# A change to a kernel

A Trainium2 kernel in raw Bass. Each change is traced through the code before it is run; then its result is given, and at the end why.

## The inputs

From the reference program:

~~~python
kernel_name = 'mk_flamingo_gated_d2_seqx_r8_1cd242'
~~~

The reference program's inputs, by name, type and shape:

~~~text
x: float32 [32, 128, 128]
ctx_1024: float32 [32, 77, 128]
g_xattn: float32 [2]
g_ffn: float32 [2]
L0_xattn_wq: float32 [128, 1024]
L0_xattn_wk: float32 [128, 1024]
L0_xattn_wv: float32 [128, 1024]
L0_xattn_wo: float32 [1024, 128]
L0_xattn_bo: float32 [128]
L0_xattn_w1: float32 [128, 512]
L0_xattn_b1: float32 [512]
L0_xattn_w2: float32 [512, 128]
L0_xattn_b2: float32 [128]
L0_xattn_ln1_g: float32 [128]
L0_xattn_ln1_b: float32 [128]
L0_xattn_ln2_g: float32 [128]
L0_xattn_ln2_b: float32 [128]
L0_ffn_gate_w: float32 [64, 128]
L0_ffn_gate_bias: float32 [64]
L0_ffn_Wg: float32 [64, 88, 128]
L0_ffn_Wu: float32 [64, 88, 128]
L0_ffn_Wd: float32 [64, 128, 88]
L0_ffn_Sg: float32 [176, 128]
L0_ffn_Su: float32 [176, 128]
L0_ffn_Sd: float32 [128, 176]
L1_xattn_Wq: float32 [32, 128]
L1_xattn_bq: float32 [32]
L1_xattn_Wk: float32 [32, 128]
L1_xattn_bk: float32 [32]
L1_xattn_Wv: float32 [128, 128]
L1_xattn_bv: float32 [128]
L1_ffn_scale: float32 [128]
L1_ffn_gate_w: float32 [16, 128]
L1_ffn_gate_b: float32 [16]
L1_ffn_mlp1_w: float32 [16, 256, 128]
L1_ffn_mlp1_b: float32 [16, 256]
L1_ffn_mlp2_w: float32 [16, 128, 128]
L1_ffn_mlp2_b: float32 [16, 128]
~~~

## The kernel

This version passes the check below. Parts that the changes do not touch are left out, as marked.

~~~python
import math
from contextlib import ExitStack
import numpy as np
import concourse.bass as bass
from concourse import mybir
F32 = mybir.dt.float32
BF16 = mybir.dt.bfloat16
I32 = mybir.dt.int32
U32 = mybir.dt.uint32
ALU = mybir.AluOpType
ACT = mybir.ActivationFunctionType
AX_X = mybir.AxisListType.X
P = 128
D = 128
B = 32
NC_CTX = 77
H, DH = 16, 64
INNER = H * DH
MLP = 512
E, NG, EI = 64, 8, 88
TOPK, TOPG = 8, 4
E1, K1 = 16, 4
QK = 32
EPS = 1e-5
CHUNKS = 2
TC = B // CHUNKS
G = 4
GC = TC // G
SLOTS = TC * P * TOPK // P + E
SS = SLOTS // G
ROW = D + E
BIG = 65536.0
GONE = -1e30
LIMIT, ALPHA = 7.0, 1.702
V_LN1G, V_LN1B, V_LN2G, V_LN2B, V_B1, V_SCALE, V_BM1 = 0, 1, 2, 3, 4, 8, 9
V_BQ, V_BK, V_GATES, V_END = 25, 26, 27, 31
R_LN1G, R_LN1B, R_BO, R_B2, R_BV, R_GBIAS, R_GB1, R_END = 0, 128, 256, 384, 512, 640, 704, 720
C_ID, C_UP, C_STEP, C_SLOT, C_HOT = 0, 128, 256, 272, 274
class Steps:
    def __init__(self, sem, eng):
        self.sem, self.eng, self.base, self.k = sem, eng, 0, 0
    def done(self, ins):
        ins.then_inc(self.sem, 1)
        self.k += 1
    def wait(self):
        self.eng.wait_ge(self.sem, self.base + self.k)
    def step(self, ins):
        self.done(ins)
        self.wait()
    def loop(self, lo, hi, body, per):
        start = self.base + self.k
        with self.eng.Fori(lo, hi) as i:
            self.base, self.k = (i - lo) * per + start, 0
            body(i)
            assert self.k == per, self.k
        self.base, self.k = start + (hi - lo) * per, 0
def build(nc, a):
    one = lambda i: bass.ds(i, 1)
    ctx = ExitStack()
    with ctx:
        def sb(name, shape, dt=F32):
            return ctx.enter_context(nc.sbuf_tensor("sb_" + name, shape, dt))
        def sem(name):
            return ctx.enter_context(nc.semaphore(name))
        X = sb("X", [P, B, D])
        Yf = sb("Y", [P, B * D])
        Y = Yf[:, :].rearrange("p (b d) -> p b d", b=B)
        XR = sb("XR", [P, TC, ROW])
        WGU = sb("WGU", [P, E, 2 * EI])
        RW_ = sb("RW", [P, E * D])
        WD = RW_[0:EI, :].rearrange("p (e d) -> p e d", e=E)
        CTX = RW_[0:NC_CTX, 0:B * D].rearrange("p (b d) -> p b d", b=B)
        WVT = RW_[0:DH, B * D:B * D + H * D].rearrange("p (h d) -> p h d", h=H)
        WO = RW_[0:DH, B * D + H * D:B * D + 2 * H * D].rearrange("p (h d) -> p h d", h=H)
        AW = sb("AW", [P, 4096])
        WQ, WK = AW[:, 0:1024], AW[:, 1024:2048]
        WH = AW[:, 2048:4096].rearrange("p (h d) -> p h d", h=H)
# ... lines 78 to 81 left out
        VEC = sb("VEC", [P, V_END])
        ROWS = sb("ROWS", [P, R_END])
        CON = sb("CON", [P, C_HOT])
        TG = sb("TG", [P, 4])
        GWT = sb("GWT", [P, E])
        SGW = sb("SGW", [P, 4, EI])
        SDW = sb("SDW", [EI, 2, D])
        UPB = sb("UPB", [P, P], BF16)
        ONB = sb("ONB", [P, P], BF16)
        SELB = sb("SELB", [P, TC, E], BF16)
        CSB = sb("CSB", [P, TC, E], BF16)
        POS = sb("POS", [P, B * TOPK], U32)
        TE = sb("TE", [P, CHUNKS, 2], I32)
        TER = sb("TER", [1, CHUNKS * SLOTS], I32)
        ZT = sb("ZT", [P, G * D])
        BS = sb("BS", [P, TC, 6])
        BSC = sb("BSC", [P, TC, 6])
        ST = sb("ST", [P, 7, TC])
        BSX = sb("BSX", [P, TC, 6])
        STX = sb("STX", [P, 3, TC])
        STC = sb("STC", [NC_CTX, 2, TC])
        N2 = sb("N2", [P, 2 * H])
        RN = sb("RN", [P, 2 * H])
        NT = sb("NT", [P, 4, E])
        PAUSE = sb("PAUSE", [P, 1])
        PS = ctx.enter_context(nc.psum_tensor("PS", [P, 8, 512], F32))
        ID = CON[:, C_ID:C_ID + P]
        SQQ, SQK, QN, KN, QT, PB, GB = (A1[:, 1024 * i:1024 * (i + 1)] for i in range(7))
        ZC, VN = RT5[0:NC_CTX, 1024:1024 + D], RT5[0:NC_CTX, 1152:1152 + D]
        QNT, KNT = RT5[:, 1280:1280 + D], RT5[:, 1408:1408 + NC_CTX]
        ZERO = RT5[:, 0:ROW]
        HT = A1[:, 0:2048].rearrange("p (c n) -> p c n", c=4)
        XT = A1[:, 2048:2560]
        TMP = A1[:, 2560:3072]
        SIL = A1[0:EI, 3072:4096].rearrange("p (c n) -> p c n", c=2)
        SHH = A1[0:EI, 4096:5120].rearrange("p (c n) -> p c n", c=2)
        RS, RC, RA, RB, RK = (RT5[:, 1024 * i:1024 * (i + 1)] for i in range(5))
        XB = [A1[:, 768 * i:768 * (i + 1)].rearrange("p (t n) -> p t n", t=G) for i in range(4)]
        EXT = A1[:, 3072:3584]
        ESI = A1[:, 3584:3584 + G * EI].rearrange("p (t n) -> p t n", t=G)
        EH = A1[:, 4096:4096 + G * EI].rearrange("p (t n) -> p t n", t=G)
        EHT = [A1[0:EI, 4608 + 512 * i:5120 + 512 * i] for i in range(2)]
        YB = [A1[:, 5632 + 512 * i:6144 + 512 * i].rearrange("p (t n) -> p t n", t=G) for i in range(2)]
        W1E = RT5[:, 0:2048].rearrange("p (e n) -> p e n", e=E1)
        W2E = RT5[:, 2048:4096].rearrange("p (e n) -> p e n", e=E1)
        LW = RT5[:, 4096:5120]
        WQT, WKT, WVT1, GW1 = LW[:, 0:32], LW[:, 32:64], LW[:, 64:192], LW[:, 192:208]
        B2S = LW[0:48, 208:336]
        HOT = XR[:, :, :].rearrange("p t n -> p (t n)")[:, 0:E1 * P // 2].bitcast(BF16)
        HOTF = AW[:, 0:2048]
        GBUF = [Yf[:, 1024 * i:1024 * (i + 1)] for i in range(4)]
        CG = AW[0:NC_CTX, 0:512].rearrange("p (t n) -> p t n", t=G)
        CT = AW[:, 512:512 + G * NC_CTX]
        KP = AW[0:QK, 1024:1024 + G * NC_CTX]
        VP = AW[0:NC_CTX, 1536:2048].rearrange("p (t n) -> p t n", t=G)
        QP = AW[0:QK, 2048:2560]
        ZS = AW[0:NC_CTX, 2560:3072]
        HM = [A1[:, 512 * i:512 * (i + 1)] for i in range(2)]
        SG = [A1[:, 1024 + 512 * i:1536 + 512 * i] for i in range(2)]
        XTL = A1[:, 2048:2560]
        SX = [A1[:, 3072 + 512 * i:3584 + 512 * i] for i in range(2)]
        AT = A1[:, 4096:4608]
        RED = A1[:, 6656:6656 + D]
        LB = WGU[:, :, :].rearrange("p e n -> p (e n)")
        TT, ZB = LB[:, 0:2048], LB[:, 2048:4096]
        RTF = LB[0:48, 4096:6144]
        RTB = LB[:, 6144:7168].bitcast(BF16)
        GL, GO = (LB[:, 7168 + 320 * i:7488 + 320 * i].rearrange("p (t e) -> p t e", t=TC) for i in range(2))
        GM8 = LB[:, 7808:7936].rearrange("p (t e) -> p t e", t=TC)
        GD, GSA, GSB, GSEL = (LB[:, 7936 + 256 * i:8192 + 256 * i] for i in range(4))
        R48 = LB[:, 8960:9728].rearrange("p (t j e) -> p t j e", t=TC, j=3)
        HIB = LB[:, 9728:9856].bitcast(BF16).rearrange("p (t e) -> p t e", t=TC)
        GSUM = LB[:, 9856:9856 + TC]
        xs = [nc.dram_tensor(f"sorted_rows{c}", [SLOTS * P, ROW], F32).ap() for c in range(CHUNKS)]
        ys = [nc.dram_tensor(f"sorted_out{c}", [SLOTS * P, D], F32).ap() for c in range(CHUNKS)]
        te_d = nc.dram_tensor("slot_experts", [CHUNKS, SLOTS], I32).ap()
# ... lines 158 to 175 left out
        e_ld = [sem(f"ex_load{i}") for i in range(4)]
        e_t, e_te, e_gu, e_si, e_h, e_ht, e_hte, e_y, e_ye = (sem("ex_" + n) for n in (
            "xT", "xT_out", "gu", "silu", "h", "hT", "hT_out", "y", "y_out"))
        e_st = [sem(f"ex_store{i}") for i in range(2)]
        l_g = [sem(f"l2_gather{i}") for i in range(4)]
# ... lines 181 to 189 left out
        def bank(n, k=1, p0=0, p1=P):
            return PS[p0:p1, n:n + k, :].rearrange("p a n -> p (a n)")
        gu_bank = [PS[:, 1 + 2 * u:3 + 2 * u, :].rearrange("p a (c n) -> p (a c) n", c=2) for u in range(2)]
        def chunk_tiles(c):
            return c * TC, (c + 1) * TC
        def slot_experts(eng, c, i):
            return nc.values_load_multi_w_load_instructions(
                TER[0:1, bass.ds(i * G + c * SLOTS, G)], engines=[eng.engine], min_val=0, max_val=E - 1,
                skip_runtime_bounds_check_because="the table holds the lesser of a count and E - 1")[1]
        NGR = B // G
        def t3(x, n=G):
            return x.rearrange("p (t e) -> p t e", t=n)
        def layer2_act(act):
            def attention(c):
                lo, hi = c * GC, (c + 1) * GC
                def projections(g):
                    act.wait_ge(n_t, g + 1)
                    nc.scalar.activation(XTL, bank(0), ACT.Copy).then_inc(n_te, 1)
                    act.wait_ge(n_ct, g + 1)
                    nc.scalar.activation(CT, bank(1)[:, 0:G * NC_CTX], ACT.Copy).then_inc(n_cte, 1)
                    act.wait_ge(n_q, g + 1)
                    nc.scalar.activation(QP, bank(2, 1, 0, QK), ACT.Identity,
                                         bias=VEC[0:QK, V_BQ:V_BQ + 1]).then_inc(n_qe, 1)
                    act.wait_ge(n_kv, g + 1)
                    nc.scalar.activation(KP, bank(3, 1, 0, QK)[:, 0:G * NC_CTX], ACT.Identity,
                                         bias=VEC[0:QK, V_BK:V_BK + 1]).then_inc(n_kpe, 1)
                def scores(g):
                    act.wait_ge(n_s, g + 1)
                    nc.scalar.activation(ZS, bank(5, 1, 0, NC_CTX), ACT.Tanh,
                                         scale=0.5 / math.sqrt(QK)).then_inc(n_se, 1)
# ... lines 220 to 224 left out
            def route(c):
                for i in range(GC):
                    act.wait_ge(n_t2, c * GC + i + 1)
                    nc.scalar.activation(TT[:, i * 512:(i + 1) * 512], bank(i), ACT.Identity,
                                         scale=VEC[:, V_SCALE:V_SCALE + 1]).then_inc(n_t2e, 1)
                act.wait_ge(n_d, c + 1)
                nc.scalar.activation(GSA, GD, ACT.Silu)
                nc.scalar.activation(GSB, GD, ACT.Silu, scale=-1.0).then_inc(n_de, 1)
                for i in range(GC):
                    act.wait_ge(n_rt, c * GC + i + 1)
                    nc.scalar.activation(RTF[:, i * 512:(i + 1) * 512], bank(i, 1, 0, 48), ACT.Copy)
                    nc.scalar.activation(RTB[0:48, i * 512:(i + 1) * 512], bank(i, 1, 0, 48), ACT.Copy).then_inc(n_rte, 1)
            def experts(c):
                lo, hi = c * GC, (c + 1) * GC
                def sums(g):
                    act.wait_ge(l_y, g * E1 + (E1 + 2))
                    nc.scalar.activation(AT, PS[:, one(g % 2 + 4), :].rearrange("p a n -> p (a n)"),
                                         ACT.Copy).then_inc(n_acce, 1)
                def group(g, first=False):
                    for e in range(E1):
                        act.wait_ge(l_hm, g * E1 + (e + 3))
                        act.wait_ge(l_sx, g * E1 + (e + 1))
                        nc.scalar.activation(SG[e % 2], HM[e % 2], ACT.Silu, scale=ALPHA).then_inc(l_sg, 1)
                        if e == 1 and not first:
                            sums(g - 1)
                group(lo, True)
# ... lines 251 to 258 left out
        def layer2_dve(dve, S, bn, tile_stats, add_rows, add_to_x):
# ... lines 260 to 264 left out
                def z(g):
                    for t in range(G):
                        i = (g - lo) * G + t
                        ins = v.tensor_scalar(ZT[:, t * D:(t + 1) * D], X[:, g * G + t, :], mean[:, one(i)],
                                              rstd[:, one(i)], ALU.subtract, ALU.mult)
                    ins.then_inc(n_z, 1)
                def values(g):
                    dve.wait_ge(n_kv, g + 1)
                    v.tensor_tensor(VP, bank(4, 1, 0, NC_CTX).rearrange("p (t n) -> p t n", t=G),
                                    ROWS[0:NC_CTX, R_BV:R_BV + D].unsqueeze(1).to_broadcast([NC_CTX, G, D]),
                                    ALU.add).then_inc(n_vpe, 1)
                def sigmoid(g):
                    dve.wait_ge(n_se, g + 1)
                    v.tensor_scalar(ZS, ZS, 0.5, 0.5, ALU.mult, ALU.add).then_inc(n_sh, 1)
                def x(g):
                    dve.wait_ge(n_o, g + 1)
                    tiles = bass.ds(g * G, G)
                    v.scalar_tensor_tensor(X[:, tiles, :], t3(bank(6)), TG[:, 2:3], X[:, tiles, :], ALU.mult,
                                           ALU.add).then_inc(n_x, 1)
                    dve.wait_ge(n_x, g + 1)
                    bn(X, BS, ([(g - lo) * G + t for t in range(G)], [g * G + t for t in range(G)]))
# ... lines 286 to 289 left out
                def body(g):
                    sigmoid(g)
                    dve.wait_ge(n_t, g + 2)
                    z(g + 2)
                    x(g)
                    values(g + 1)
# ... lines 296 to 305 left out
                def z(g):
                    for t in range(G):
                        i = (g - lo) * G + t
                        ins = v.tensor_scalar(t3(ZB, TC)[:, i, :], X[:, g * G + t, :], mean[:, one(i)],
                                              both[:, one(i)], ALU.subtract, ALU.mult)
                    ins.then_inc(n_z2, 1)
# ... lines 312 to 350 left out
            def experts(c):
                lo, hi = c * GC, (c + 1) * GC
                def x(g):
                    dve.wait_ge(n_f, g + 1)
                    tiles = bass.ds(g * G, G)
                    v.scalar_tensor_tensor(X[:, tiles, :], t3(bank(7)), TG[:, 3:4], X[:, tiles, :], ALU.mult, ALU.add).then_inc(l_fin, 1)
                def group(g, first=False):
                    for e in range(E1 + 2):
# ... lines 359 to 363 left out
                        if e >= 2:
# ... lines 365 to 368 left out
                            v.scalar_tensor_tensor(SX[k % 2], SG[k % 2], (LIMIT + 1.0) / ALPHA, bank(2 + k % 2),
                                                   ALU.mult, ALU.mult).then_inc(l_sx, 1)
                        if e == 5 and not first:
                            x(g - 1)
                        if c + 1 < CHUNKS and e >= 6 and e < 18:
# ... lines 374 to 389 left out
            for i in range(2):
                dve.wait_ge(e_st[i], 16 * (SS // 2) * CHUNKS)
            S.done(v.memset(RTB, 0.0))
            S.done(v.memset(GL[:, :, E1:E1 + 4], GONE))
# ... lines 394 to 397 left out
        def layer2_pe(pe):
            mm = nc.tensor.matmul
            def attention(c):
                lo, hi = c * GC, (c + 1) * GC
                def projections(g, first=False):
# ... lines 403 to 414 left out
                    mm(bank(3, 1, 0, QK)[:, 0:G * NC_CTX], WKT, CT, start=True, stop=True)
                    if not first:
                        pe.wait_ge(n_vpe, g)
                    for t in range(G):
# ... lines 419 to 421 left out
                def scores(g):
                    pe.wait_ge(n_qe, g + 1)
                    pe.wait_ge(n_kpe, g + 1)
                    for t in range(G):
                        ins = mm(PS[0:NC_CTX, 5, t * P:(t + 1) * P], KP[:, t * NC_CTX:(t + 1) * NC_CTX],
                                 QP[:, t * P:(t + 1) * P], start=True, stop=True)
                    ins.then_inc(n_s, 1)
                def out(g):
                    pe.wait_ge(n_sh, g + 1)
                    pe.wait_ge(n_vpe, g + 1)
                    for t in range(G):
                        ins = mm(PS[:, 6, t * D:(t + 1) * D], ZS[:, t * P:(t + 1) * P], VP[:, t, :],
                                 start=True, stop=True)
                    ins.then_inc(n_o, 1)
# ... lines 436 to 459 left out
            def experts(c):
                lo, hi = c * GC, (c + 1) * GC
                def acc(g):
                    return PS[:, one(g % 2 + 4), :].rearrange("p a n -> p (a n)")
                def cols(x, g):
                    return x[:, bass.ds((g - lo) * 512, 512)]
                def sums(g):
                    pe.wait_ge(n_acce, g + 1)
                    for t in range(G):
                        ins = nc.tensor.transpose(PS[:, 7, t * P:(t + 1) * P], AT[:, t * P:(t + 1) * P], ID)
                    ins.then_inc(n_f, 1)
                def group(g, first=False):
                    for e in range(E1 + 3):
# ... lines 473 to 482 left out
                        if e >= 3:
                            k = e - 3
                            pe.wait_ge(l_sx, g * E1 + (k + 3))
                            mm(acc(g), W2E[:, k, :], SX[k % 2], start=False, stop=(k == E1 - 1)).then_inc(l_y, 1)
                        if e == 2 and not first:
                            sums(g - 1)
                pe.wait_ge(n_rte, hi)
# ... lines 490 to 501 left out
        def _(sp):
# ... lines 503 to 526 left out
            def rows_of(t, step):
                return t[bass.ds(step * (G * P), G * P), :].rearrange("(p t) n -> p t n", p=P)
            for c in range(CHUNKS):
                o = c * SS
                for i in range(2):
                    sp.wait_ge(p_sc[i], 16 * TOPK * (TC // 2) * (c + 1))
                def load(i, r):
                    sp.dma_start(XB[r][:, :, :], rows_of(xs[c], i)).then_inc(e_ld[r], 16)
                def store(i, r):
                    sp.wait_ge(e_ye, o + i + 1)
                    sp.dma_start(rows_of(ys[c], i), YB[r % 2][:, :, :]).then_inc(e_st[r % 2], 16)
                if c == 0:
                    sp.wait_ge(r_x, B // G)
                for i in range(4):
                    if c:
                        sp.wait_ge(e_h, o - 4 + i + 2)
                    load(i, i)
                with sp.Fori(0, SS // 4 - 1) as q:
                    for r in range(4):
                        sp.wait_ge(e_h, q * 4 + (o + r + 2))
                        load(q * 4 + (r + 4), r)
                        store(q * 4 + r, r)
                for r in range(4):
                    store(SS - 4 + r, r)
            sp.wait_ge(l_dve, 1)
            sp.dma_start(CG[:, :, :], a["ctx"][:, 0:G, :]).then_inc(l_cg, 16)
# ... lines 553 to 562 left out
        def _(pool):
            def rows(c):
                if c:
                    for i in range(2):
                        pool.wait_ge(p_sc[i], 16 * TOPK * (TC // 2) * c)
                with pool.Fori(c * GC, (c + 1) * GC) as g:
                    pool.wait_ge(r_z, g + 1)
                    dst = XR[:, bass.ds(g * G - c * TC, G), 0:D]
                    nc.gpsimd.tensor_copy(dst, ZT[:, :].rearrange("p (t d) -> p t d", t=G)).then_inc(r_zc, 1)
# ... lines 572 to 589 left out
            def gather(c):
                lo, hi = chunk_tiles(c)
                for i in range(2):
                    pool.wait_ge(e_st[i], 16 * (SS // 2) * (c + 1))
                for b in range(lo, hi):
                    r = b % 4
# ... lines 596 to 608 left out
        def _(act):
            S = Steps(astep, act)
            act.wait_ge(ld_c, 48)
            nc.scalar.activation(TG[:], VEC[:, V_GATES:V_GATES + 4], ACT.Tanh).then_inc(gates, 1)
            for i in range(4):
                act.wait_ge(wh_mm, i + 1)
                nc.scalar.activation(AW[:, 2048 + 512 * i:2560 + 512 * i], bank(1 + i), ACT.Copy).then_inc(wh_ok, 1)
            def attention(c):
                lo, hi = chunk_tiles(c)
                def qk_in(b):
                    act.wait_ge(a_t, b + 1)
                    nc.scalar.activation(QNT, PS[:, 0, 0:P], ACT.Identity,
                                         bias=VEC[:, V_LN1B:V_LN1B + 1], scale=VEC[:, V_LN1G:V_LN1G + 1])
                    nc.scalar.activation(KNT, PS[:, 0, P:P + NC_CTX], ACT.Identity,
                                         bias=VEC[:, V_LN1B:V_LN1B + 1],
                                         scale=VEC[:, V_LN1G:V_LN1G + 1]).then_inc(a_qk, 1)
                def q_sq(b):
                    act.wait_ge(a_q, b + 1)
                    nc.scalar.activation(SQQ, bank(1, 2), ACT.Square).then_inc(a_sq, 1)
                def k_sq(b):
                    act.wait_ge(a_k, b + 1)
                    nc.scalar.activation(SQK[0:NC_CTX, :], bank(3, 2, 0, NC_CTX), ACT.Square).then_inc(a_sq, 1)
                def roots(b, j):
                    act.wait_ge(a_n2, b * 2 + (1 + j))
                    h = slice(j * H, (j + 1) * H)
                    nc.scalar.activation(RN[:, h], N2[:, h], ACT.Sqrt).then_inc(a_rt, 1)
                def out2(ready, done, dst, b):
                    act.wait_ge(ready, b + 1)
                    nc.scalar.activation(dst, bank(5, 2), ACT.Copy).then_inc(done, 1)
                def g_out(b, j):
                    act.wait_ge(a_g, b * 2 + (1 + j))
                    nc.scalar.activation(GB[:, 512 * j:512 * (j + 1)], bank(5 + j), ACT.Copy).then_inc(a_ge, 1)
                qk_in(lo)
                q_sq(lo)
# ... lines 643 to 659 left out
            def mlp(c):
                lo, hi = c * GC, (c + 1) * GC
                def z_out(g):
                    act.wait_ge(m_t, g + 1)
                    nc.scalar.activation(XT, bank(0), ACT.Identity, bias=VEC[:, V_LN2B:V_LN2B + 1],
                                         scale=VEC[:, V_LN2G:V_LN2G + 1]).then_inc(m_te, 1)
                def gelu(g):
                    for n in range(4):
                        act.wait_ge(m_h, g * 4 + (n + 1))
                        nc.scalar.activation(HT[:, n, :], bank(1 + n), ACT.Gelu,
                                             bias=VEC[:, V_B1 + n:V_B1 + n + 1]).then_inc(m_he, 1)
                z_out(lo)
                gelu(lo)
                with act.Fori(lo, hi - 1) as g:
                    z_out(g + 1)
                    gelu(g + 1)
            def route(c):
                lo, hi = c * GC, (c + 1) * GC
                def z_out(g):
                    act.wait_ge(r_t, g + 1)
                    nc.scalar.activation(XT, bank(0), ACT.Copy).then_inc(r_te, 1)
                def silus(g):
                    for n in range(2):
                        act.wait_ge(r_gu, g * 2 + (n + 1))
                        nc.scalar.activation(SIL[:, n, :], bank(1 + 2 * n, 1, 0, EI), ACT.Silu).then_inc(r_si, 1)
                z_out(lo)
                silus(lo)
                with act.Fori(lo, hi - 1) as g:
                    z_out(g + 1)
                    silus(g + 1)
                act.wait_ge(r_le, (c + 1) * GC)
                nc.scalar.activation(RS, RS, ACT.Sigmoid).then_inc(t_s, 1)
                act.wait_ge(t_rank, c + 1)
                nc.scalar.activation(RA, bank(5, 2), ACT.Copy)
                nc.scalar.activation(NT[:, 1, :], bank(7)[:, 0:E], ACT.Copy).then_inc(t_rout, 1)
            def experts(c):
                o = c * SS
                def x_out(i):
                    act.wait_ge(e_t, o + i + 1)
                    nc.scalar.activation(EXT, bank(0), ACT.Copy).then_inc(e_te, 1)
                def silu(i, u):
                    act.wait_ge(e_gu, o + i + 1)
                    act.wait_ge(e_h, o + i + 1)
                    nc.scalar.activation(ESI, gu_bank[u][:, :, 0:EI], ACT.Silu).then_inc(e_si, 1)
                def y_out(i, u, first=False):
                    act.wait_ge(e_y, o + i + 1)
                    if not first:
                        act.wait_ge(e_st[u], i * 8 + (16 * (o // 2) - 8 * u))
                    nc.scalar.activation(YB[u][:, :, :].rearrange("p t n -> p (t n)"), bank(6 + u),
                                         ACT.Copy).then_inc(e_ye, 1)
                x_out(0)
                silu(0, 0)
                x_out(1)
                silu(1, 1)
                x_out(2)
                def body(i, r, first=False):
                    x_out(i + 2)
                    silu(i + 1, (r + 1) % 2)
                    y_out(i - 1, (r - 1) % 2, first)
                body(1, 1, c == 0)
                body(2, 2, c == 0)
                if c == 0:
                    act.wait_ge(t_rw, CHUNKS)
                    for dst, name in ((W1E, "w1e"), (W2E, "w2e"), (WQT, "wqT1"), (WKT, "wkT1"), (WVT1, "wvT1"),
                                      (GW1, "gw1"), (B2S, "b2s")):
                        act.dma_start(dst, a[name]).then_inc(ld_l, 16)
                    act.dma_start(HOTF, a["hot"]).then_inc(ld_hot, 16)
                with act.Fori(0, (SS - 8) // 4) as q:
                    for r in range(4):
                        body(q * 4 + (3 + r), 3 + r)
                i = 3 + (SS - 8)
                while i + 2 < SS:
                    body(i, i % 4)
                    i += 1
                silu(SS - 1, 1)
                y_out(SS - 3, 1)
                y_out(SS - 2, 0)
                y_out(SS - 1, 1)
            for c in range(CHUNKS):
                attention(c)
                mlp(c)
                route(c)
            for c in range(CHUNKS):
                experts(c)
            layer2_act(act)
        @block.vector
        def _(dve):
            v = nc.vector
            S = Steps(dstep, dve)
            v.memset(ZERO, 0.0)
            S.done(v.memset(N2[:], 1.0))
            S.done(v.memset(ONB[:], 1.0))
            S.done(v.memset(NT[:, 3, :], 1.0))
            dve.wait_ge(ld_c, 48)
            v.tensor_copy(UPB[:], CON[:, C_UP:C_UP + P]).then_inc(cbf, 1)
            dve.sem_inc(a_y, 1)
            dve.sem_inc(m_x, 1)
            dve.wait_ge(ld_x[0], 32)
            dve.wait_ge(gates, 1)
            def rsqrt(dst, src, tmp):
                S.step(v.tensor_scalar(tmp.bitcast(I32), src.bitcast(I32), 1, None, ALU.logical_shift_right))
                S.step(v.tensor_scalar(dst.bitcast(I32), tmp.bitcast(I32), -1, 0x5F3759DF, ALU.mult, ALU.add))
                for _ in range(3):
                    S.step(v.scalar_tensor_tensor(tmp, dst, -0.5, dst, ALU.mult, ALU.mult))
                    S.step(v.tensor_tensor(tmp, tmp, src, ALU.mult))
                    S.step(v.scalar_tensor_tensor(dst, tmp, 1.5, dst, ALU.add, ALU.mult))
            def norms(stats, mean, inv, work, twice=False):
                f = lambda k: stats[:, :, k]
                n = 2 if twice else 1
                w, t = work[:, 0:2], work[:, 2:4]
                S.done(v.tensor_tensor(mean, f(1), f(4), ALU.add))
                S.done(v.tensor_tensor(t[:, 0], f(1), f(4), ALU.subtract))
                S.step(v.tensor_tensor(w[:, 1], f(2), f(5), ALU.add))
                S.done(v.tensor_scalar(mean, mean, 0.5, None, ALU.mult))
                S.step(v.scalar_tensor_tensor(t[:, 0], t[:, 0], 0.25, t[:, 0], ALU.mult, ALU.mult))
                S.step(v.scalar_tensor_tensor(w[:, 1], w[:, 1], 1.0 / D, t[:, 0], ALU.mult, ALU.add))
                S.step(v.tensor_scalar(w[:, 0], w[:, 1], EPS, None, ALU.add))
                if twice:
                    S.step(v.scalar_tensor_tensor(w[:, 1], w[:, 0], EPS, w[:, 1], ALU.mult, ALU.add))
                rsqrt(inv[:, 0:n], w[:, 0:n], t[:, 0:n])
            def bn(src, dst, places):
                v.memset(PAUSE[:], 0.0)
                for i, j in zip(*places):
                    ins = v.bn_stats(dst[:, i, :], src[:, j, :])
                S.done(ins)
            mean, rstd = ST[:, 0, :], ST[:, 1, :]
            k = slice(0, NC_CTX)
            def tile_stats(tiles, rms=False):
                S.wait()
                norms(BS[:, tiles, :], mean[:, tiles], ST[:, 1:3, tiles], ST[:, 3:7, tiles], rms)
            def first_stats():
                def four(q):
                    for j in range(G):
                        v.bn_stats(BSX[:, q * G + j, :], X[:, q * G + j, :])
                        ins = v.bn_stats(BSC[k, q * G + j, :], CTX[:, q * G + j, :])
                    S.done(ins)
                S.loop(0, TC // G, four, 1)
            def attention_stats():
                S.wait()
                norms(BSX, STX[:, 0, :], STX[:, 1:3, :], ST[:, 3:7, :], True)
                norms(BSC[k], STC[:, 0, :], STC[:, 1:2, :], ST[k, 3:7, :])
            def attention(c):
# ... lines 802 to 804 left out
                def z(b):
                    i = b - lo
                    v.tensor_scalar(ZT[:, 0:D], X[:, b, :], meanx[:, one(i)], bothx[:, one(i)], ALU.subtract, ALU.mult)
                    v.tensor_scalar(ZC, CTX[:, b, :], meanc[:, one(i)], rstdc[:, one(i)],
                                    ALU.subtract, ALU.mult).then_inc(a_z, 1)
                def next_z(b):
                    dve.wait_ge(a_t, b)
                    z(b)
                def next_stats(b):
                    v.bn_stats(BSX[:, b - lo, :], X[:, b + TC, :])
                    S.done(v.bn_stats(BSC[k, b - lo, :], CTX[:, b + TC, :]))
                def residual(b):
                    i = b - lo
                    S.step(v.tensor_scalar(Y[:, b, :], X[:, b, :], meanx[:, one(i)], rstdx[:, one(i)],
                                           ALU.subtract, ALU.mult))
                    S.done(v.tensor_tensor(Y[:, b, :], Y[:, b, :], ROWS[:, R_BO:R_BO + D], ALU.add))
                def vn(b):
                    i = b - lo
                    S.step(v.tensor_scalar(VN, CTX[:, b, :], meanc[:, one(i)], rstdc[:, one(i)],
                                           ALU.subtract, ALU.mult))
                    S.step(v.tensor_tensor(VN, VN, ROWS[k, R_LN1G:R_LN1G + D], ALU.mult))
                    v.tensor_tensor(VN, VN, ROWS[k, R_LN1B:R_LN1B + D], ALU.add).then_inc(a_vn, 1)
                def normalise(b, j, n, squares, src, dst, done):
                    h = slice(j * H, (j + 1) * H)
                    dve.wait_ge(a_sq, b * 2 + (1 + j))
                    v.tensor_reduce(N2[0:n, h], squares.rearrange("p (h d) -> p h d", h=H), AX_X,
                                    ALU.add).then_inc(a_n2, 1)
                    dve.wait_ge(a_rt, b * 2 + (1 + j))
                    S.step(v.tensor_scalar(RN[0:n, h], RN[0:n, h], 1e-12, None, ALU.max))
                    S.step(v.reciprocal(RN[0:n, h], RN[0:n, h]))
                    v.tensor_tensor(dst.rearrange("p (h d) -> p h d", h=H), src.rearrange("p (h d) -> p h d", h=H),
                                    RN[0:n, h].unsqueeze(2).to_broadcast([n, H, DH]), ALU.mult).then_inc(done, 1)
                def queries(b):
                    normalise(b, 0, P, SQQ, bank(1, 2), QN, a_qn)
                def keys(b):
                    normalise(b, 1, NC_CTX, SQK[k, :], bank(3, 2, 0, NC_CTX), KN[k, :], a_kn)
                def y(b):
                    dve.wait_ge(a_o, b + 1)
                    v.tensor_tensor(Y[:, b, :], bank(7)[:, 0:D], Y[:, b, :], ALU.add).then_inc(a_y, 1)
                    dve.wait_ge(a_y, b + 2)
                    bn(Y, BS, ([b - lo], [b]))
# ... lines 846 to 854 left out
                def body(b, last=False):
                    if not last:
                        next_z(b + 2)
                    if c + 1 < CHUNKS:
                        next_stats(b)
                    residual(b)
                    queries(b + 1)
                    dve.wait_ge(a_p, b + 1)
                    vn(b + 1)
                    keys(b + 1)
                    if last:
                        residual(b + 1)
                        if c:
                            dve.wait_ge(r_z, c * GC)
                        tile_stats(slice(0, TC - 2))
                    y(b)
# ... lines 871 to 879 left out
                def z(g):
                    for t in range(G):
                        i = (g - lo) * G + t
                        ins = v.tensor_scalar(ZT[:, t * D:(t + 1) * D], Y[:, g * G + t, :], mean[:, one(i)],
                                              rstd[:, one(i)], ALU.subtract, ALU.mult)
                    ins.then_inc(m_z, 1)
                def x(g):
                    dve.wait_ge(m_o, g + 1)
                    tiles = bass.ds(g * G, G)
                    tmp = TMP.rearrange("p (t d) -> p t d", t=G)
                    S.step(v.tensor_tensor(tmp, bank(5).rearrange("p (t d) -> p t d", t=G), Y[:, tiles, :], ALU.add))
                    S.step(v.tensor_tensor(tmp, tmp, ROWS[:, R_B2:R_B2 + D].unsqueeze(1).to_broadcast([P, G, D]),
                                           ALU.add))
                    v.scalar_tensor_tensor(X[:, tiles, :], tmp, TG[:, 0:1], X[:, tiles, :], ALU.mult,
                                           ALU.add).then_inc(m_x, 1)
                    dve.wait_ge(m_x, g + 2)
                    bn(X, BS, ([(g - lo) * G + t for t in range(G)], [g * G + t for t in range(G)]))
# ... lines 897 to 902 left out
                def body(g):
                    dve.wait_ge(m_t, g + 2)
                    z(g + 2)
                    x(g)
# ... lines 907 to 911 left out
            def route(c):
# ... lines 913 to 918 left out
                def z(g):
                    for t in range(G):
                        i = (g - lo) * G + t
                        ins = v.tensor_scalar(ZT[:, t * D:(t + 1) * D], X[:, g * G + t, :], mean[:, one(i)],
                                              rstd[:, one(i)], ALU.subtract, ALU.mult)
                    ins.then_inc(r_z, 1)
                def rest(g):
                    dve.wait_ge(r_l, g + 1)
                    v.tensor_copy(RS.rearrange("p (g n) -> p g n", g=GC)[:, g - lo, :], bank(7)[:, 0:G * E],
                                  ).then_inc(r_le, 1)
                    for n in range(2):
                        dve.wait_ge(r_si, g * 2 + (n + 1))
                        v.tensor_tensor(SHH[:, n, :], SIL[:, n, :], bank(2 + 2 * n, 1, 0, EI), ALU.mult).then_inc(r_h, 1)
                    dve.wait_ge(r_o, g + 1)
                    v.scalar_tensor_tensor(X[:, bass.ds(g * G, G), :], bank(5).rearrange("p (t d) -> p t d", t=G),
                                           TG[:, 1:2], X[:, bass.ds(g * G, G), :], ALU.mult, ALU.add).then_inc(r_x, 1)
# ... lines 935 to 944 left out
            def choose(c):
                t3 = lambda x, n=TC: x.rearrange("p (t e) -> p t e", t=n)
                C = t3(RC)
# ... lines 948 to 951 left out
                N = TC * NG
# ... lines 953 to 983 left out
                A = t3(RA)
# ... lines 985 to 1000 left out
            def weights():
                S.step(v.tensor_copy(t16(RB), SELB[:, :, :]))
                S.step(v.tensor_tensor(RS, RS, RB, ALU.mult))
                sm = RK[:, 512:512 + TC]
                S.step(v.tensor_reduce(sm, t16(RS), AX_X, ALU.add))
                S.step(v.tensor_scalar(sm, sm, 1e-20, None, ALU.add))
                S.step(v.reciprocal(sm, sm))
                S.step(v.tensor_scalar(sm, sm, 2.5, None, ALU.mult))
                S.done(v.tensor_tensor(XR[:, :, D:ROW], t16(RS), sm.unsqueeze(2).to_broadcast([P, TC, E]), ALU.mult))
# ... lines 1010 to 1022 left out
                for j in range(2):
                    w = RS[0:n, 64 * j:64 * j + 64]
                    S.done(v.tensor_scalar(w, end[0:n], CON[0:n, C_SLOT + j:C_SLOT + j + 1], None, ALU.is_le))
                S.wait()
                S.step(v.tensor_reduce(NT[0:n, 0, 0:2], RS[0:n, 0:128].rearrange("p (j e) -> p j e", j=2), AX_X, ALU.add))
                v.tensor_scalar(TE[0:n, c, :], NT[0:n, 0, 0:2], E - 1.0, None, ALU.min).then_inc(t_te, 1)
            def positions(c):
                base = NT[:, 2, :]
                m8 = t16(RK[:, 0:TC * 8])
                S.step(v.tensor_tensor(t16(RA), t16(RA),
                                       base.unsqueeze(1).to_broadcast([P, TC, E]), ALU.add))
                S.step(v.tensor_scalar(RA, RA, -1.0, BIG, ALU.mult, ALU.add))
                S.step(v.tensor_tensor(RA, RA, RB, ALU.mult))
                for t in range(TC):
                    ins = v.max(m8[:, t, :], t16(RA)[:, t, :])
                S.step(ins)
                pos = POS[:, c * TC * TOPK:(c + 1) * TC * TOPK]
                slot, r4 = (RS[:, 128 * i:128 * (i + 1)].bitcast(U32) for i in range(2))
                S.step(v.tensor_scalar(pos, RK[:, 0:TC * 8], -1.0, BIG, ALU.mult, ALU.add))
                S.done(v.tensor_scalar(slot, pos, 7, G - 1, ALU.logical_shift_right, ALU.bitwise_and))
                S.step(v.tensor_scalar(r4, pos, P - 1, 2, ALU.bitwise_and, ALU.logical_shift_left))
                S.step(v.tensor_tensor(slot, slot, r4, ALU.bitwise_or))
                S.step(v.tensor_scalar(pos, pos, 9, 9, ALU.logical_shift_right, ALU.logical_shift_left))
                v.tensor_tensor(pos, pos, slot, ALU.bitwise_or).then_inc(t_rw, 1)
                dve.wait_ge(t_rw, c + 1)
            def add_rows(b, r):
                dve.wait_ge(l_g[r], (b - r) * (4 * TOPK) + 16 * TOPK)
                S.done(v.tensor_reduce(RED, GBUF[r].rearrange("p (k d) -> p d k", k=TOPK), AX_X, ALU.add))
            def add_to_x(b, lo):
                S.wait()
                v.scalar_tensor_tensor(X[:, b, :], RED, TG[:, 1:2], X[:, b, :], ALU.mult, ALU.add).then_inc(l_red, 1)
                dve.wait_ge(l_red, b + 1)
                bn(X, BS, ([b - lo], [b]))
            def experts(c):
                o = c * SS
                dve.wait_ge(t_ter, 16 * (c + 1))
                def h(i, r):
                    e = slot_experts(dve, c, i)
                    dve.wait_ge(e_si, o + i + 1)
                    dve.wait_ge(e_ht, o + i + 1)
                    for t in range(G):
                        ins = v.scalar_tensor_tensor(EH[:, t, :], ESI[:, t, :], XB[r][:, t, one(e[t] + D)],
                                                     gu_bank[r % 2][:, t, EI:2 * EI], ALU.mult, ALU.mult)
                    ins.then_inc(e_h, 1)
                def hT_out(i, r):
                    dve.wait_ge(e_ht, o + i + 2)
                    v.tensor_copy(EHT[r % 2], bank(5, 1, 0, EI)).then_inc(e_hte, 1)
                h(0, 0)
                def body(i, r):
                    hT_out(i, r)
                    h(i + 1, (r + 1) % 4)
                done = 0
                if not c:
                    last = CHUNKS - 1
                    done = 4
                    body(0, 0)
                    weights()
                    body(1, 1)
                    slots(last)
                    body(2, 2)
                    positions(last)
                    body(3, 3)
                else:
                    done = GC * 8
                    start = (c - 1) * TC
                    def steps8(q):
                        for r in range(8):
                            body(q * 8 + r, r % 4)
                            b = q * 4 + (start + r // 2)
                            if r % 2:
                                add_to_x(b, start)
                            else:
                                add_rows(b, r // 2)
                    S.loop(0, GC, steps8, 8)
                with dve.Fori(done // 4, SS // 4 - 1) as q:
                    for r in range(4):
                        body(q * 4 + r, r)
                if c:
                    tile_stats(slice(0, TC))
                for i in range(SS - 4, SS - 1):
                    body(i, i % 4)
                hT_out(SS - 1, 3)
            first_stats()
            attention_stats()
            for c in range(CHUNKS):
                attention(c)
                mlp(c)
                route(c)
            dve.sem_inc(e_h, 1)
            for c in range(CHUNKS):
                experts(c)
            layer2_dve(dve, S, bn, tile_stats, add_rows, add_to_x)
        @block.tensor
        def _(pe):
            mm = nc.tensor.matmul
            pe.wait_ge(ld_c, 48)
            pe.wait_ge(ld_w, 64)
            for i in range(4):
                for j in range(4):
                    h = 4 * i + j
                    ins = mm(PS[:, 1 + i, j * D:(j + 1) * D], WVT[:, h, :], WO[:, h, :], start=True, stop=True)
                ins.then_inc(wh_mm, 1)
            pe.wait_ge(wh_ok, 4)
            def attention(c):
                lo, hi = chunk_tiles(c)
                def T(b):
                    pe.wait_ge(a_z, b + 1)
                    nc.tensor.transpose(PS[:, 0, 0:P], ZT[:, 0:D], ID)
                    nc.tensor.transpose(PS[:, 0, P:P + NC_CTX], ZC, ID[0:NC_CTX, 0:NC_CTX]).then_inc(a_t, 1)
                def q(b):
                    pe.wait_ge(a_qk, b + 1)
                    for j in range(2):
                        ins = mm(PS[:, 1 + j, :], QNT, WQ[:, 512 * j:512 * (j + 1)], start=True, stop=True)
                    ins.then_inc(a_q, 1)
                def k(b):
                    for j in range(2):
                        ins = mm(PS[0:NC_CTX, 3 + j, :], KNT, WK[:, 512 * j:512 * (j + 1)], start=True, stop=True)
                    ins.then_inc(a_k, 1)
                def qT(b):
                    pe.wait_ge(a_qn, b + 1)
                    for j in range(8):
                        ins = nc.tensor.transpose(bank(5, 2)[:, j * P:(j + 1) * P], QN[:, j * P:(j + 1) * P], ID)
                    ins.then_inc(a_qt, 1)
                def p(b):
                    pe.wait_ge(a_qte, b + 1)
                    pe.wait_ge(a_kn, b + 1)
                    pe.wait_ge(a_vn, b + 1)
                    for j in range(2):
                        ins = mm(PS[:, 5 + j, :], VN, KN[0:NC_CTX, 512 * j:512 * (j + 1)], start=True, stop=True)
                    ins.then_inc(a_p, 1)
                def g(b):
                    pe.wait_ge(a_pe, b + 1)
                    for h in range(H):
                        r = DH * (h % 2)
                        ins = mm(PS[r:r + DH, 5 + h // 8, (h // 2 % 4) * D:(h // 2 % 4 + 1) * D],
                                 PB[:, h * DH:(h + 1) * DH], WH[:, h, :], start=True, stop=True)
                        if h % 8 == 7:
                            ins.then_inc(a_g, 1)
                def o(b):
                    pe.wait_ge(a_y, b + 1)
                    for j in range(8):
                        if j % 4 == 0:
                            pe.wait_ge(a_ge, b * 2 + (1 + j // 4))
                        ins = mm(PS[:, 7, 0:D], QT[:, j * P:(j + 1) * P], GB[:, j * D:(j + 1) * D],
                                 start=(j == 0), stop=(j == 7))
                    ins.then_inc(a_o, 1)
# ... lines 1169 to 1183 left out
            def transposes(ready, done, g):
                pe.wait_ge(ready, g + 1)
                for t in range(G):
                    ins = nc.tensor.transpose(PS[:, 0, t * P:(t + 1) * P], ZT[:, t * D:(t + 1) * D], ID)
                ins.then_inc(done, 1)
            def mlp(c):
                lo, hi = c * GC, (c + 1) * GC
                def up(g):
                    pe.wait_ge(m_te, g + 1)
                    for n in range(4):
                        mm(bank(1 + n), W1[:, n * P:(n + 1) * P], XT, start=True, stop=True).then_inc(m_h, 1)
                def down(g):
                    pe.wait_ge(m_x, g + 1)
                    pe.wait_ge(m_he, g * 4 + 4)
                    for t in range(G):
                        for n in range(4):
                            ins = mm(PS[:, 5, t * D:(t + 1) * D], HT[:, n, t * P:(t + 1) * P],
                                     W2[:, n * D:(n + 1) * D], start=(n == 0), stop=(n == 3))
                    ins.then_inc(m_o, 1)
# ... lines 1203 to 1209 left out
            def route(c):
                lo, hi = c * GC, (c + 1) * GC
                def rest(g):
                    pe.wait_ge(r_te, g + 1)
                    for n in range(4):
                        ins = mm(bank(1 + n, 1, 0, EI), SGW[:, n, :], XT, start=True, stop=True)
                        if n % 2:
                            ins.then_inc(r_gu, 1)
                    for t in range(G):
                        ins = mm(PS[:, 7, t * E:(t + 1) * E], XT[:, t * P:(t + 1) * P], GWT[:], start=True, stop=True)
                    ins.then_inc(r_l, 1)
                def down(g):
                    pe.wait_ge(r_h, g * 2 + 2)
                    for t in range(G):
                        for n in range(2):
                            ins = mm(PS[:, 5, t * D:(t + 1) * D], SHH[:, n, t * P:(t + 1) * P], SDW[:, n, :],
                                     start=(n == 0), stop=(n == 1))
                    ins.then_inc(r_o, 1)
                transposes(r_z, r_t, lo)
                rest(lo)
                with pe.Fori(lo, hi - 1) as g:
                    transposes(r_z, r_t, g + 1)
                    down(g)
                    rest(g + 1)
                down(hi - 1)
                pe.wait_ge(t_sel, 2 * c + 2)
                flat = lambda x: x[:, :, :].rearrange("p t e -> p (t e)")
                for j in range(2):
                    mm(PS[:, 5 + j, :], UPB[:], flat(SELB)[:, 512 * j:512 * (j + 1)], start=True, stop=False)
                    mm(PS[:, 5 + j, :], ONB[:], flat(CSB)[:, 512 * j:512 * (j + 1)], start=False, stop=True)
                mm(PS[:, 7, 0:E], ONB[:], SELB[:, TC - 1, :], start=True, stop=False)
                mm(PS[:, 7, 0:E], ONB[:], CSB[:, TC - 1, :], start=False, stop=True).then_inc(t_rank, 1)
                pe.wait_ge(t_rout, c + 1)
            def experts(c):
                o = c * SS
                pe.wait_ge(t_ter, 16 * (c + 1))
                def T(i, r):
                    pe.wait_ge(e_ld[r], i * 4 + (4 * o + 16 - 4 * r))
                    for t in range(G):
                        ins = nc.tensor.transpose(PS[:, 0, t * P:(t + 1) * P], XB[r][:, t, 0:D], ID)
                    ins.then_inc(e_t, 1)
                def gu(i, r):
                    e = slot_experts(pe, c, i)
                    pe.wait_ge(e_te, o + i + 1)
                    for t in range(G):
                        ins = mm(gu_bank[r % 2][:, t, 0:2 * EI], EXT[:, t * P:(t + 1) * P], WGU[:, e[t], :],
                                 start=True, stop=True)
                    ins.then_inc(e_gu, 1)
                def hT(i):
                    pe.wait_ge(e_h, o + i + 2)
                    for t in range(G):
                        ins = nc.tensor.transpose(PS[0:EI, 5, t * P:(t + 1) * P], EH[:, t, :], ID)
                    ins.then_inc(e_ht, 1)
                def down(i, u):
                    e = slot_experts(pe, c, i)
                    pe.wait_ge(e_hte, o + i + 1)
                    if not isinstance(i, int) or i + o >= 2:
                        pe.wait_ge(e_ye, o + i - 1)
                    for t in range(G):
                        ins = mm(PS[:, 6 + u, t * D:(t + 1) * D], EHT[u][:, t * P:(t + 1) * P], WD[:, e[t], :],
                                 start=True, stop=True)
                    ins.then_inc(e_y, 1)
                T(0, 0)
                gu(0, 0)
                T(1, 1)
                gu(1, 1)
                hT(0)
                T(2, 2)
                def body(i, r):
                    gu(i + 1, (r + 1) % 4)
                    T(i + 2, (r + 2) % 4)
                    hT(i)
                    down(i - 1, (r - 1) % 2)
                body(1, 1)
                body(2, 2)
                with pe.Fori(0, (SS - 8) // 4) as q:
                    for r in range(4):
                        body(q * 4 + (3 + r), (3 + r) % 4)
                i = 3 + (SS - 8)
                while i + 2 < SS:
                    body(i, i % 4)
                    i += 1
                gu(SS - 1, 3)
                hT(SS - 2)
                down(SS - 3, 1)
                hT(SS - 1)
                down(SS - 2, 0)
                down(SS - 1, 1)
            for c in range(CHUNKS):
                if c == 0:
                    pass
                attention(c)
                if c == 0:
                    pe.wait_ge(ld_m, 32)
                mlp(c)
# ... lines 1305 to 1308 left out
            pe.wait_ge(ld_wd, 16)
            pe.sem_inc(e_ht, 1)
            for c in range(CHUNKS):
                experts(c)
            layer2_pe(pe)
_OUT = "out"
def kernel(**inputs):
# ... lines 1316 to 1321 left out
    def padded(v):
        out = np.zeros((P, 1), np.float32)
        out[:v.size, 0] = v
        return out
# ... lines 1326 to 1335 left out
    arrays = {
# ... lines 1337 to 1346 left out
        "wd": t(i["L0_ffn_Wd"].transpose(2, 0, 1)),
        "sgu": t(np.stack([i["L0_ffn_Sg"][:EI], i["L0_ffn_Su"][:EI], i["L0_ffn_Sg"][EI:], i["L0_ffn_Su"][EI:]])
                 .transpose(2, 0, 1)),
        "sd": t(i["L0_ffn_Sd"].reshape(D, 2, EI).transpose(2, 1, 0)),
        "wqT1": t(i["L1_xattn_Wq"].T),
        "wkT1": t(i["L1_xattn_Wk"].T),
# ... lines 1353 to 1368 left out
    a = {k: nc.dram_tensor("in_" + k, v.shape, mybir.dt.from_np(v.dtype), kind="ExternalInput").ap()
         for k, v in arrays.items()}
    a[_OUT] = nc.dram_tensor(_OUT, (P, B, D), F32, kind="ExternalOutput").ap()
# ... lines 1372 to 1375 left out
~~~

## The check

Each version is built for the chip and then run in the instruction-level simulator with its race detector on. The run must end, and the outputs must be finite and agree with the reference within bounds. A version can fail by a data race, a semaphore race, a deadlock, NaN or inf, wrong values, a read of memory that it has not written, or a refusal by the build. The simulator fills memory that was never written with NaN and refuses most reads of bytes that still belong to an earlier tile.

## Change 1, to the kernel above

~~~diff
--- before.py
+++ after.py
@@ -701,6 +701,9 @@
                     act.wait_ge(e_gu, o + i + 1)
                     act.wait_ge(e_h, o + i + 1)
                     nc.scalar.activation(ESI, gu_bank[u][:, :, 0:EI], ACT.Silu).then_inc(e_si, 1)
+                def hT_out(i, u):
+                    act.wait_ge(e_ht, o + i + 2)
+                    nc.scalar.activation(EHT[u], bank(5, 1, 0, EI), ACT.Copy).then_inc(e_hte, 1)
                 def y_out(i, u, first=False):
                     act.wait_ge(e_y, o + i + 1)
                     if not first:
@@ -712,9 +715,11 @@
                 x_out(1)
                 silu(1, 1)
                 x_out(2)
+                hT_out(0, 0)
                 def body(i, r, first=False):
                     x_out(i + 2)
                     silu(i + 1, (r + 1) % 2)
+                    hT_out(i, r % 2)
                     y_out(i - 1, (r - 1) % 2, first)
                 body(1, 1, c == 0)
                 body(2, 2, c == 0)
@@ -732,7 +737,9 @@
                     body(i, i % 4)
                     i += 1
                 silu(SS - 1, 1)
+                hT_out(SS - 2, 0)
                 y_out(SS - 3, 1)
+                hT_out(SS - 1, 1)
                 y_out(SS - 2, 0)
                 y_out(SS - 1, 1)
             for c in range(CHUNKS):
@@ -1064,12 +1071,8 @@
                         ins = v.scalar_tensor_tensor(EH[:, t, :], ESI[:, t, :], XB[r][:, t, one(e[t] + D)],
                                                      gu_bank[r % 2][:, t, EI:2 * EI], ALU.mult, ALU.mult)
                     ins.then_inc(e_h, 1)
-                def hT_out(i, r):
-                    dve.wait_ge(e_ht, o + i + 2)
-                    v.tensor_copy(EHT[r % 2], bank(5, 1, 0, EI)).then_inc(e_hte, 1)
                 h(0, 0)
                 def body(i, r):
-                    hT_out(i, r)
                     h(i + 1, (r + 1) % 4)
                 done = 0
                 if not c:
@@ -1101,7 +1104,6 @@
                     tile_stats(slice(0, TC))
                 for i in range(SS - 4, SS - 1):
                     body(i, i % 4)
-                hT_out(SS - 1, 3)
             first_stats()
             attention_stats()
             for c in range(CHUNKS):
@@ -1257,6 +1259,8 @@
                     ins.then_inc(e_gu, 1)
                 def hT(i):
                     pe.wait_ge(e_h, o + i + 2)
+                    if not isinstance(i, int) or i + o >= 1:
+                        pe.wait_ge(e_hte, o + i)
                     for t in range(G):
                         ins = nc.tensor.transpose(PS[0:EI, 5, t * P:(t + 1) * P], EH[:, t, :], ID)
                     ins.then_inc(e_ht, 1)
~~~

### Trace

1. Hunks in order.
   - ACT `experts`: new `hT_out(i, u)`, which waits `e_ht >= o+i+2`, copies PSUM bank 5 (partitions 0:88) to `EHT[u]` and increments `e_hte`.
   - ACT: `hT_out(0, 0)` after `x_out(2)`; `hT_out(i, r % 2)` in `body` between `silu(i+1)` and `y_out(i-1)`.
   - ACT tail: `hT_out(SS-2, 0)` and `hT_out(SS-1, 1)` among the last `y_out`s.
   - DVE: `hT_out` and its call in `body` are removed, so `body` is only `h(i+1)`.
   - DVE tail: `hT_out(SS-1, 3)` is removed.
   - PE `hT(i)`: new wait `e_hte >= o+i` unless i+o is 0.

2. Constants. SLOTS = 16*128*8/128 + 64 = 192, so SS = 48 and o is 0 or 48. `e_h` starts at 1 (`dve.sem_inc(e_h, 1)`), and `e_ht` starts at 1 (`pe.sem_inc(e_ht, 1)`). After `hT(i)`, `e_ht` = o+i+2; after `hT_out(i)`, `e_hte` = o+i+1.

3. Legality of the new copy. `bank(5, 1, 0, EI)` is [88, 512] fp32 in PSUM. `EHT[u]` is `A1[0:EI, 4608+512u : 5120+512u]`, also [88, 512]. ScalarE may read PSUM and write SBUF by the Trainium skill's PSUM page, and both operands start at partition 0. `ACT.Copy` is already used for `EXT`.

4. Count and parity of the copies. ACT issues i = 0, then bodies 1 and 2, then the Fori with q = 0..9 and r = 0..3 giving i = 3..42, then the while loop with 43, 44, 45, then 46 and 47: 48 per chunk. In the Fori, i = 4q+3+r has the parity of (3+r) % 2, the `u` passed. 46 uses buffer 0 and 47 uses buffer 1. PE reads: `down(i-1, (r-1) % 2)`; for i = 3, `down(2, 0)` reads `EHT[0]`, which `hT_out(2, 0)` wrote. The tail's `down(45,1)`, `down(46,0)`, `down(47,1)` match.

5. Can PE overwrite bank 5 before ACT has read it? Formerly DVE order put the copy ahead of h(i+1), and PE waited on `e_h`. That link is gone. The new wait gives `hT(1)` `e_hte >= 1`, `hT(20)` `e_hte >= 20`, and `hT(47)` `e_hte >= 47`, each the increment of the preceding copy. In chunk 1, `hT(0)` has i+o = 48 and waits for 48. With a register index, `not isinstance(i, int)` keeps the wait. Only `hT(0)` of chunk 0 lacks it, with no earlier expert copy to protect. Earlier use of bank 5 in `route` ends with `bank(5, 2)` copied by ACT and `pe.wait_ge(t_rout, c + 1)`. Overwrite is excluded by `pe.wait_ge(e_hte, o + i)`.

6. Can ACT read bank 5 too early or while PE writes? It waits `e_ht >= o+i+2`, the increment attached to the last of the four transposes. The next group cannot start before the copy, so the count cannot run ahead of the data. DVE now reads only banks 1 to 4 here, and `down` writes banks 6 and 7. No bank 5 collision remains.

7. WAR on `EHT[u]`. `hT_out(i)` overwrites what `down(i-2)` read. PE issues `down(i-2)` in body(i-1), before `hT(i)`; for i = 20, `down(18)` is in body(19) and `hT(20)` follows. The Trainium skill's TensorE page says matmuls start and complete in program order, so `e_ht >= 22` implies down(18) finished. At the tail, `down(44)` precedes `hT(46)` and `down(45)` precedes `hT(47)`. At the chunk seam, `down(46)` and `down(47)` precede chunk 1's `hT(0)`. Closed by the wait on `e_ht`.

8. RAW on `EHT`. `down(i)` waits `e_hte >= o+i+1`, exactly copy i. Copies come from one engine, in strict FIFO per the skill, so the count identifies the copy; both chunks use ACT, with no second incrementing engine in the printed lines.

9. What did DVE lose with the removed wait? `EH` must not be overwritten before `hT(i)` reads it. `h(i+1)` still has `dve.wait_ge(e_ht, o + i + 1)` at its own index, thus `e_ht >= o+i+2`, the same threshold. `ESI` is guarded by `e_si` for the read and by ACT's `e_h` wait for the next write. PE's next use of a gu bank, `gu(i+2)`, follows `hT(i)`, which waits `e_h >= o+i+2`, so h(i) has read it. `S.loop(0, GC, steps8, 8)` counts four `add_rows` and four `bn` increments; `body` never contributed to S.

10. Deadlock, opening. PE: T0, gu0, T1, gu1, then `hT(0)` needs `e_h >= 2`, from `h(0)`, which needs `silu(0)` and `e_ht >= 1`. ACT: `x_out(1)` needs T1; `silu(1)` needs gu1 and h(0); `x_out(2)` needs T2, after hT(0). Then `hT_out(0)` needs `e_ht >= 2`, already produced. PE body(1): gu(2) needs `e_te >= 3`, from x_out(2). `hT(1)` needs `e_h >= 3` and `e_hte >= 1`. h(1) needs silu(1) and hT(0). All are earlier events.

11. Deadlock, the ACT stall at `act.wait_ge(t_rw, CHUNKS)`. ACT arrives after body(2), with silu up to 3 and copies up to 2. DVE must run h(1), `weights()`, h(2), `slots(last)`, h(3), `positions(last)`. h(3) needs `e_si >= 4`, from silu(3), and `e_ht >= 4`, from `hT(2)`. `hT(2)` needs `e_h >= 4`, from h(2), and `e_hte >= 2`, from copy 1 in ACT body(1). None lies behind the stall. Parts of `slots` are left out; its printed lines do not touch `e_hte` or bank 5.

12. Middle trip, i = 20. ACT: x_out(22) needs T(22), which follows gu(21), which needs x_out(21). silu(21) needs h(20), which needs silu(20) and hT(19). hT_out(20) needs hT(20), which needs h(20) and copy 19. y_out(19) needs down(19), which needs copy 19 and `e_ye >= 18`. Each edge points to an earlier ACT action or an action PE reaches first.

13. Tail. silu(47) needs gu(47), enabled by x_out(47) in ACT body(45), and h(46). Copy 46 needs hT(46), which needs `e_h >= 48` and `e_hte >= 46`. y_out(45) needs down(45). Copy 47 needs hT(47): PE places it after down(45), with `e_h >= 49` from h(47) and `e_hte >= 47` from copy 46. h(47) needs silu(47) and hT(46). y_out(46) comes after copy 47, while down(46) and down(47) need only copies 46 and 47 and `e_ye` 45 and 46. `down(47)` needs `e_ye >= 46`: y_out(45) has raised it to 46. No cycle; chunk 1 repeats with 48 added.

14. First write of `EHT` over old data. `EHT[0]` overlaps `SHH` (4096:5120) and `EHT[1]` overlaps `PB` (5120:6144). Their last readers are PE matmuls `down` in `route` and `g` in attention, both ahead of `hT(0)` on PE, and ACT waits on hT(0)'s increment. The old writers precede those readers through `r_h` and `a_pe`. Left-out `choose` lines are not judged.

15. Hand-over to layer 2. DVE no longer observes hT(47) on its own. Before `v.memset(RTB, 0.0)` it waits `e_st[i] >= 16*24*2 = 768`; those stores follow `e_ye`, hence every down. Bank 5 is rewritten by PE, which waited `e_hte >= 96` in `down(47)`. Layer 2's `AT` ends at 4608 and `RED` starts at 6656, so neither overlaps `EHT`.

16. Weighing. No printed line yields a cycle, an uncovered access or a wrong buffer. The riskiest new access is ACT's late read of bank 5 against PE's next transposes, closed by `pe.wait_ge(e_hte, o + i)`; the ACT stall on `t_rw` is clear because copy 1 precedes it. The forecast is a pass.

Verdict before the run: it passes the check (chance of passing: 95 in 100).

### Result

The version passed the check.

## Why change 1 passed

A near version failed with a data race:

~~~text
PsumBankConflict: PSUM bank conflict (core 0): PE WRITE(PS) and the earlier Activation READ(PS) both use PSUM bank 5, partitions 0-31, and nothing orders them: the earlier instruction is Activation instruction #401 and engine PE is only synchronized with Activation instructions through #400.
Prior Instruction I-2283 : ACT Activation wait:S[ex_hT]>=2 out=[dt.float32@sb_A1_set+4608:[[7168, 88], [1, 512]]] in=[dt.float32@PS_set+2560:[[4096, 88], [1, 512]], 0, 1, 0] func=ActivationFunctionType.Copy  update:S[ex_hT_out]++1
[cut]
~~~

From that version to this one:

~~~diff
--- before.py
+++ after.py
@@ -1260,4 +1260,6 @@
                 def hT(i):
                     pe.wait_ge(e_h, o + i + 2)
+                    if not isinstance(i, int) or i + o >= 1:
+                        pe.wait_ge(e_hte, o + i)
                     for t in range(G):
                         ins = nc.tensor.transpose(PS[0:EI, 5, t * P:(t + 1) * P], EH[:, t, :], ID)
~~~

The weak point is PSUM bank 5: `hT(i)` transposes into it and `hT_out(i)` reads it. In the kernel before the change, DVE ran the copy before `h(i+1)`. PE's wait on `e_h` in `hT(i+1)` therefore covered the copy as well. With the copy on ACT, `e_h` says nothing about it. `e_te` for slot group i+2 comes from `x_out(i+2)`, which ACT issues before copy i.

The line that keeps it right is `pe.wait_ge(e_hte, o + i)`. Copy i-1 raises `e_hte` to exactly o+i, and the increment is attached to the copy itself.

The near version lacks only that wait and its guard. Its message names an Activation read with `wait:S[ex_hT]>=2` and output at `sb_A1_set+4608`. That is `hT_out(0, 0)` writing `EHT[0]`. PE was synchronized through #400, likely `x_out(2)`, one instruction short of the copy, #401. The PE write is cut from the message, and is likely the first transpose of `hT(1)`.

The message supplies the deciding rule, that a bank shared by two engines needs an order. The Trainium skill's PSUM page agrees: a TensorE write meeting a ScalarE read on one bank and quadrant is a collision.

The other direction, copy against earlier `down`, is closed by `e_ht` and PE program order.

On a chip. No chip run of this version is shown, and a pass in the simulator leaves that open.

The trace in hindsight. The forecast was right. Step 5 decided it: it named the lost link through `e_h` and matched the new wait to each preceding copy. The recount agrees: 48 copies per chunk, `e_hte` at 96 after both chunks, and 768 for each `e_st`. The pass agrees with the deadlock walks of steps 10 to 13, including the stall on `t_rw`. Step 11 had to leave part of `slots` unread and step 14 part of `choose`; the simulator run shows no fault there.

To carry over. When a PSUM evacuation moves to another engine, check whether the producer's wait before reusing that bank still covers the copy. A wait on the old engine's later work covered it only through that engine's order.
